# A change to a kernel

A Trainium2 kernel in raw Bass. Each change is traced through the code before it is run; then its result is given, and at the end why.

## The inputs

The reference program's inputs, by name, type and shape:

~~~text
x: float32 [50000, 96]
src: int32 [25000]
dst: int32 [25000]
edge_attr_4: float32 [25000, 4]
edge_attr_96: float32 [25000, 96]
L0_gnn_W_edge: float32 [96, 96]
L0_gnn_b_edge: float32 [96]
L0_gnn_eps: float32 []
L0_gnn_W1: float32 [96, 96]
L0_gnn_b1: float32 [96]
L0_gnn_W2: float32 [96, 96]
L0_gnn_b2: float32 [96]
L1_gnn_W_node: float32 [96, 96]
L1_gnn_b_node: float32 [96]
L1_gnn_g_node: float32 [96]
L1_gnn_beta_node: float32 [96]
L1_gnn_W_edge: float32 [4, 96]
L1_gnn_b_edge: float32 [96]
L1_gnn_g_edge: float32 [96]
L1_gnn_beta_edge: float32 [96]
L1_gnn_W_msg: float32 [288, 96]
L1_gnn_b_msg: float32 [96]
L1_gnn_g_msg: float32 [96]
L1_gnn_beta_msg: float32 [96]
~~~

## The kernel

This version passes the check below. Parts that the changes do not touch are left out, as marked.

~~~python
from contextlib import ExitStack
import concourse.bass as bass
from concourse import mybir
FP32 = mybir.dt.float32
BF16 = mybir.dt.bfloat16
INT32 = mybir.dt.int32
ALU = mybir.AluOpType
ACT = mybir.ActivationFunctionType
AX = mybir.AxisListType
P = 128
NODES, EDGES, C, CE = 50000, 25000, 96, 4
LN_EPS = BN_EPS = 1e-5
G = 4
W = G * P
NT = -(-NODES // W) * G
NG = NT // G
ET = -(-EDGES // P)
EG = ET // G
TILES = NT + 1
DUMP = NT - 1
EDGES_LAST = EDGES - (ET - 1) * P
EW_LAST = EDGES - (EG - 1) * W
NW_LAST = NODES - (NG - 1) * W
assert ET % G == 0 and G == 4 and DUMP * P >= NODES and NG == 2 * EG
C1 = C + 1
DEGREE, ONES, UROWS = C, C + 1, C + 2
ZN = 72
ZW = TILES * C1 // ZN
START = 4
def done(g):
    return g + 1 + START
def ago(g, n):
    return g + 1 + START - n
def landed(turn):
    return 16 * (turn + 1)
def pairs_landed(g, pair=0):
    return 16 * (g * 2 + pair)
class Step:
    def __init__(self, it, pos, unroll, count=None):
        self.it, self.pos, self.unroll, self.count = it, pos, unroll, count
    def group(self, lag):
        return self.it * self.unroll + (self.pos - lag)
    def slot(self, lag, depth=2):
        return (self.pos - lag) % depth
    def turn(self, lag, depth=2):
        return self.it * (self.unroll // depth) + (self.pos - lag) // depth
    def live(self, lag):
        return self.count is None or 0 <= self.group(lag) < self.count
    def last(self, lag):
        return self.count is not None and self.group(lag) == self.count - 1
    def again(self, lag, n=2):
        return self.count is None or self.group(lag) >= n
def run_steps(eng, count, lag, step, unroll):
    first, last = lag // unroll + 1, count // unroll
    for t in range(first * unroll):
        step(Step(t // unroll, t % unroll, unroll, count))
    with eng.Fori(first, last) as it:
        for pos in range(unroll):
            step(Step(it, pos, unroll))
    for t in range(last * unroll, count + lag):
        step(Step(t // unroll, t % unroll, unroll, count))
def settle_waits(eng, mark):
    eng.sem_inc(mark, 1)
class Phase:
    def __init__(self, nc, name):
        self.nc, self.name, self.stack = nc, name, ExitStack()
        self.counts = []
    def __enter__(self):
        self.stack.__enter__()
        return self
    def __exit__(self, *a):
        return self.stack.__exit__(*a)
    def sb(self, name, shape, dt=FP32):
        return self.stack.enter_context(self.nc.sbuf_tensor(f"{self.name}_{name}", shape, dt))
    def ps(self, name, shape, dt=FP32):
        return self.stack.enter_context(self.nc.psum_tensor(f"{self.name}_ps_{name}", shape, dt))
    def sem(self, name):
        return self.stack.enter_context(self.nc.semaphore(f"{self.name}_{name}"))
    def sems(self, name, n=2):
        return [self.sem(f"{name}{i}") for i in range(n)]
    def count(self, name):
        s = self.sem(name)
        self.counts.append(s)
        return s
    def prime(self, eng):
        for s in self.counts:
            eng.sem_inc(s, START)
class Kept:
    pass
def span(start, n):
    return slice(start, start + n) if isinstance(start, int) else bass.ds(start, n)
def tiles(g, n=G):
    return span(g * G, n)
def per_tile(a):
    return a.rearrange("p (t o) -> p t o", o=1).broadcast_to([P, a.shape[1], C])
def edge_phase_0(nc, d, k):
    with Phase(nc, "e0") as ph:
        xs = ph.sb("xs", [P, 4, G, C])
        eaT = ph.sb("eaT", [C1, 2, W])
        ea4T = ph.sb("ea4T", [CE, 2, W])
        dr = ph.sb("dst_row", [P, 2, W], INT32)
        h = ph.sb("h", [P, 2, G, C])
        msg = ph.sb("msg", [P, 2, G, C1])
        efT = ph.sb("efT", [C, 2, W])
        S = ph.sb("same_dst", [P, 2, G, 2 * P])
        tot = ph.sb("tot", [P, 2, G, C1])
        junk = ph.sb("junk", [P, G, 2 * P], BF16)
        first = ph.sb("first_mask", [P, 2, 2 * P])
        bn = ph.sb("bn", [P, 2, 3 * G, 2, 3])
        mean2 = ph.sb("mean2", [P, 2, 3 * G])
        dif = ph.sb("dif", [P, 2, 3 * G])
        sq = ph.sb("squares", [P, 2, 3 * G])
        dif2 = ph.sb("dif2", [P, 2, 3 * G])
        var4 = ph.sb("var4", [P, 2, 3 * G])
        sd = ph.sb("std", [P, 2, 3 * G])
        rs = ph.sb("rstd", [P, 2, 3 * G])
        nb = ph.sb("nbias", [P, 2, G])
        earlier = ph.sb("earlier", [P, 2, G])
        dup = ph.sb("dup", [P, 2, G])
        shift = ph.sb("shift", [P, 2, G])
        srci = ph.sb("src_i", [P, ET], INT32)
        dsti = ph.sb("dst_i", [P, ET], INT32)
        lo = ph.sb("lo", [P, ET], INT32)
        hi = ph.sb("hi", [P, ET], INT32)
        dump = ph.sb("dump_less_row", [P, ET])
        dumpi = ph.sb("dump_i", [P, G], INT32)
        dumpf = ph.sb("dump_f", [P, G])
        gidx = ph.sb("gather_idx", [P, 4, G], INT32)
        sidx = ph.sb("scatter_idx", [P, 2, G], INT32)
        zero = ph.sb("zero", [P, ZW])
        ps_pre = [ph.ps(f"pre{s}", [P, G, C]) for s in range(2)]
        ps_tot = [ph.ps(f"tot{s}", [P, G, C1]) for s in range(2)]
        ps_ef = [ph.ps(f"ef{s}", [C, W]) for s in range(2)]
        const_in, idx_in = ph.sem("const_in"), ph.sem("idx_in")
        zero_made, agg0_zeroed = ph.sem("zero_made"), ph.sem("agg0_zeroed")
        masks_made, masks_filled = ph.sem("masks_made"), ph.sem("masks_filled")
        rows_made, ones_made = ph.sem("rows_made"), ph.sem("ones_made")
        ea_in, ea4_in, dr_in, x_in = (ph.sems(n) for n in ("ea_in", "ea4_in", "dr_in", "x_in"))
        xs_in, scattered = ph.sems("xs_in", 4), ph.sems("scattered")
        gidx_made = ph.count("gidx_made")
        bn_made, halves_made, dif2_made, var_made = (ph.count(n) for n in ("bn_made", "halves_made", "dif2_made", "var_made"))
        std_made, rs_made, nb_made = ph.count("std_made"), ph.count("rs_made"), ph.count("nb_made")
        h_made, msg_made = ph.count("h_made"), ph.count("msg_made")
        S_made, earlier_made, dup_made = ph.count("S_made"), ph.count("earlier_made"), ph.count("dup_made")
        shift_made, srow_made, sidx_made = ph.count("shift_made"), ph.count("srow_made"), ph.count("sidx_made")
        pre_made, ef_made, tot_made = ph.count("pre_made"), ph.count("ef_made"), ph.count("tot_made")
        efr_made, efst_made, tot_out = ph.count("efr_made"), ph.count("efst_made"), ph.count("tot_out")
        pool_mark, dve_mark = ph.sem("pool_mark"), ph.sem("dve_mark")
        xrows = d["x"].rearrange("p t c -> (p t) c")
        aggrows = d["agg0"].rearrange("p t c -> (p t) c")
        LAG = 6
        def steps(eng, step):
            run_steps(eng, EG, LAG, step, 4)
        with nc.Block() as block:
            @block.sync
            def _(sp):
                sp.dma_start(srci[:, :], d["src_col"]).then_inc(idx_in, 16)
                sp.dma_start(dsti[:, :], d["dst_col"]).then_inc(idx_in, 16)
                for to, of in ((k.w_e0[:, :], d["w_e0"]), (k.w_ef[:, :], d["w_ef"]), (k.b_ef[:, :], d["b_ef"]),
                               (k.one_eps[:, :], d["eps"].broadcast_to([P, 1])),
                               (k.w1[:, :], d["w1"]), (k.b1[:, :], d["b1"]), (k.w2[:, :], d["w2"]),
                               (k.w_node[:, :], d["w_node"]), (k.b_node[:, :], d["b_node"]),
                               (k.w_msg[:, :, :], d["w_msg"].rearrange("a i o -> i a o")),
                               (k.b_msg[C:C1, :], d["b_msg"]), (k.bn_gb[:, :], d["bn_gb"])):
                    sp.dma_start(to, of).then_inc(const_in, 16)
                def step(t):
                    if t.live(0):
                        g, s = t.group(0), t.slot(0)
                        sp.wait_ge(ef_made, ago(g, 2))
                        sp.dma_start(ea4T[:, s, :], d["ea4T"][:, span(g * W, W)]).then_inc(ea4_in[s], 16)
                        sp.wait_ge(bn_made, ago(g, 2))
                        sp.dma_start(k.R[:, span(g * 2 * G, 2 * G), :], d["x"][:, span(g * 2 * G, 2 * G), :]).then_inc(x_in[s], 16)
                    if t.live(2):
                        g, s = t.group(2), t.slot(2)
                        sp.wait_ge(pre_made, ago(g, 2))
                        sp.dma_start(eaT[0:C, s, :], d["eaT"][:, span(g * W, W)]).then_inc(ea_in[s], 16)
                        sp.wait_ge(earlier_made, ago(g, 2))
                        sp.dma_start(dr[:, s, :], d["dst_row"][:, span(g * W, W)].broadcast_to([P, W])).then_inc(dr_in[s], 16)
                for t in range(2):
                    step(Step(0, t, 4, EG))
                sp.wait_ge(zero_made, 1)
                flat = d["agg0"].rearrange("p t c -> p (t c)")
                with sp.Fori(0, ZN) as i:
                    sp.dma_start(flat[:, bass.ds(i * ZW, ZW)], zero[:, :]).then_inc(agg0_zeroed, 16)
                sp.dma_start(flat[:, ZN * ZW:TILES * C1], zero[:, 0:TILES * C1 - ZN * ZW]).then_inc(agg0_zeroed, 16)
                for t in range(2, 4):
                    step(Step(0, t, 4, EG))
                with sp.Fori(1, EG // 4) as it:
                    for pos in range(4):
                        step(Step(it, pos, 4))
                for t in range(EG // 4 * 4, EG + 2):
                    step(Step(t // 4, t % 4, 4, EG))
            @block.gpsimd
            def _(pool):
                ph.prime(pool)
                pool.memset(zero[:, :], 0.0).then_inc(zero_made, 1)
                pool.memset(k.ident[:, :], 0.0).then_inc(masks_filled, 1)
                pool.memset(first[:, :, :], 1.0).then_inc(masks_filled, 1)
                pool.memset(msg[:, :, :, C:C1], 1.0).then_inc(ones_made, 1)
                pool.wait_ge(masks_filled, 2)
                pool.affine_select(out=k.ident[:, :], in_=k.ident[:, :], compare_op=ALU.not_equal, fill=1.0,
                                   base=0, pattern=[[-1, P]], channel_multiplier=1).then_inc(masks_made, 1)
                for u in range(2):
                    pool.affine_select(out=first[:, u, :], in_=first[:, u, :], compare_op=ALU.is_gt, fill=0.0,
                                       base=u * P, pattern=[[-1, 2 * P]], channel_multiplier=1).then_inc(masks_made, 1)
                for u in range(2):
                    pool.iota(dumpi[:, u:G:2], pattern=[[0, G // 2]], base=DUMP + u, channel_multiplier=TILES).then_inc(masks_made, 1)
                def gather(t, j):
                    s = t.slot(0, 4)
                    if j == 0:
                        pool.wait_ge(gidx_made, done(t.group(0)))
                        pool.wait_ge(h_made, ago(t.group(0), 4))
                        settle_waits(pool, pool_mark)
                    pool.indirect_dma_start(out=xs[:, s, j, :], out_offset=None, in_=xrows,
                                            in_offset=bass.IndirectOffsetOnAxis(ap=gidx[:, s, j:j + 1], axis=0)).then_inc(xs_in[s], 16)
                def scatter(t, j):
                    g = t.group(6)
                    if j == 0:
                        pool.wait_ge(tot_out, done(g))
                        pool.wait_ge(sidx_made, done(g))
                        if not t.again(6, 1):
                            pool.wait_ge(agg0_zeroed, 16 * (ZN + 1))
                    if j == 2 or j == 0 and t.again(6, 1):
                        for u in range(2):
                            pool.wait_ge(scattered[u], pairs_landed(g, j // 2))
                        settle_waits(pool, pool_mark)
                    pool.indirect_dma_start(out=aggrows, out_offset=bass.IndirectOffsetOnAxis(ap=sidx[:, t.slot(6), j:j + 1], axis=0),
                                            in_=tot[:, t.slot(6), j, :], in_offset=None, compute_op=ALU.add,
                                            bounds_check=P * TILES - 1, oob_is_err=True).then_inc(scattered[j % 2], 16)
                def step(t):
                    for half in range(2):
                        if t.live(6):
                            for j in (2 * half, 2 * half + 1):
                                scatter(t, j)
                        if t.live(0):
                            for j in (2 * half, 2 * half + 1):
                                gather(t, j)
                steps(pool, step)
                for u in range(2):
                    pool.wait_ge(scattered[u], pairs_landed(EG))
            @block.vector
            def _(dve):
                V = nc.vector
                V.memset(eaT[C:C1, :, :], 1.0).then_inc(ones_made, 1)
                dve.wait_ge(idx_in, 32)
                n = 0
                for of, to in ((srci, k.src_row), (dsti, k.dst_row)):
                    V.tensor_scalar(lo[:, :], of[:, :], P - 1, None, ALU.bitwise_and).then_inc(rows_made, 1)
                    V.tensor_scalar(hi[:, :], of[:, :], 7, None, ALU.logical_shift_right).then_inc(rows_made, 1)
                    dve.wait_ge(rows_made, n + 2)
                    V.scalar_tensor_tensor(to[:, :], lo[:, :], float(TILES), hi[:, :], ALU.mult, ALU.add).then_inc(rows_made, 1)
                    n += 3
                    dve.wait_ge(rows_made, n)
                V.tensor_copy(k.dst_f[:, :], dsti[:, :])
                dve.wait_ge(masks_made, 5)
                V.tensor_copy(dumpf[:, :], dumpi[:, :]).then_inc(rows_made, 1)
                dve.wait_ge(rows_made, n + 1)
                V.tensor_tensor(dump[:, :].rearrange("p (g j) -> p g j", j=G),
                                dumpf[:, :].rearrange("p (o j) -> p o j", o=1).broadcast_to([P, EG, G]),
                                k.dst_row[:, :].rearrange("p (g j) -> p g j", j=G), ALU.subtract).then_inc(rows_made, 1)
                dve.wait_ge(const_in, 16 * 12)
                V.tensor_scalar(k.one_eps[:, :], k.one_eps[:, :], 1.0, None, ALU.add)
                V.memset(k.ln_eps[:, :], LN_EPS).then_inc(rows_made, 1)
                dve.wait_ge(rows_made, n + 3)
                def step(t):
                    if t.live(0):
                        V.tensor_copy(gidx[:, t.slot(0, 4), :], k.src_row[:, tiles(t.group(0))]).then_inc(gidx_made, 1)
                    if t.live(3):
                        g, s = t.group(3), t.slot(3)
                        dve.wait_ge(std_made, done(g))
                        V.reciprocal(rs[:, s, :], sd[:, s, :]).then_inc(rs_made, 1)
                        dve.wait_ge(rs_made, done(g))
                        V.scalar_tensor_tensor(nb[:, s, :], mean2[:, s, 0:G], -0.5, rs[:, s, 0:G], ALU.mult, ALU.mult).then_inc(nb_made, 1)
                        V.tensor_scalar(k.mean[:, span(g * 2 * G, 2 * G)], mean2[:, s, G:3 * G], 0.5, None, ALU.mult)
                        V.tensor_scalar(k.rstd[:, span(g * 2 * G, 2 * G)], rs[:, s, G:3 * G], k.one_eps[:, :], None, ALU.mult)
                        dve.wait_ge(efr_made, done(g))
                        V.bn_stats(k.ef_bn[:, span(g, 1), :], efT[:, s, 0:EW_LAST if t.last(3) else W]).then_inc(efst_made, 1)
                    if t.live(5):
                        g, s = t.group(5), t.slot(5)
                        dve.wait_ge(srow_made, done(g))
                        if t.again(5):
                            for u in range(2):
                                dve.wait_ge(scattered[u], pairs_landed(g - 1))
                        settle_waits(dve, dve_mark)
                        V.tensor_copy(sidx[:, s, :], k.scatter_row[:, tiles(g)]).then_inc(sidx_made, 1)
                    if t.live(2):
                        g, s = t.group(2), t.slot(2)
                        dve.wait_ge(x_in[s], landed(t.turn(2)))
                        dve.wait_ge(xs_in[t.slot(2, 4)], 16 * G * (t.turn(2, 4) + 1))
                        for j in range(G):
                            V.bn_stats(bn[:, s, j, :, :], xs[:, t.slot(2, 4), j, :])
                        for j in range(2 * G):
                            last = V.bn_stats(bn[:, s, G + j, :, :], k.R[:, span(g * 2 * G + j, 1), :])
                        last.then_inc(bn_made, 1)
                    if t.live(4):
                        g, s = t.group(4), t.slot(4)
                        dve.wait_ge(dr_in[s], landed(t.turn(4)))
                        dve.wait_ge(tot_made, ago(g, 2))
                        for j in range(G):
                            pair = dr[:, s, (j // 2) * 2 * P:(j // 2 + 1) * 2 * P]
                            last = V.tensor_scalar(S[:, s, j, :], pair, k.dst_f[:, span(g * G + j, 1)], None, ALU.is_equal)
                        last.then_inc(S_made, 1)
                    if t.live(2):
                        g, s = t.group(2), t.slot(2)
                        dve.wait_ge(bn_made, done(g))
                        V.tensor_tensor(mean2[:, s, :], bn[:, s, :, 0, 1], bn[:, s, :, 1, 1], ALU.add)
                        V.tensor_tensor(dif[:, s, :], bn[:, s, :, 0, 1], bn[:, s, :, 1, 1], ALU.subtract)
                        V.tensor_tensor(sq[:, s, :], bn[:, s, :, 0, 2], bn[:, s, :, 1, 2], ALU.add).then_inc(halves_made, 1)
                        dve.wait_ge(halves_made, done(g))
                        V.tensor_tensor(dif2[:, s, :], dif[:, s, :], dif[:, s, :], ALU.mult).then_inc(dif2_made, 1)
                        dve.wait_ge(dif2_made, done(g))
                        V.scalar_tensor_tensor(var4[:, s, :], sq[:, s, :], 4.0 / C, dif2[:, s, :], ALU.mult, ALU.add).then_inc(var_made, 1)
                    if t.live(4):
                        g, s = t.group(4), t.slot(4)
                        for j in range(G):
                            n = (j % 2 + 1) * P
                            at = (j // 2) * 2 * P
                            last = V.scalar_tensor_tensor(junk[:, j, 0:n], dr[:, s, at:at + n], k.dst_f[:, span(g * G + j, 1)],
                                                          first[:, j % 2, 0:n], ALU.is_equal, ALU.mult, accum_out=earlier[:, s, j:j + 1])
                        last.then_inc(earlier_made, 1)
                        dve.wait_ge(earlier_made, done(g))
                        V.tensor_scalar(dup[:, s, :], earlier[:, s, :], 0.0, None, ALU.is_gt).then_inc(dup_made, 1)
                        dve.wait_ge(dup_made, done(g))
                        V.tensor_tensor(shift[:, s, :], dup[:, s, :], dump[:, tiles(g)], ALU.mult).then_inc(shift_made, 1)
                        dve.wait_ge(shift_made, done(g))
                        V.tensor_tensor(k.scatter_row[:, tiles(g)], shift[:, s, :], k.dst_row[:, tiles(g)], ALU.add).then_inc(srow_made, 1)
                steps(dve, step)
            @block.scalar
            def _(act):
                A = nc.scalar
                act.wait_ge(rows_made, 9)
                def step(t):
                    if t.live(4):
                        g, s = t.group(4), t.slot(4)
                        act.wait_ge(pre_made, done(g))
                        act.wait_ge(tot_made, ago(g, 2))
                        A.activation(msg[:, s, :, 0:C], ps_pre[s][:, :, :], ACT.Relu).then_inc(msg_made, 1)
                    if t.live(3):
                        g, s = t.group(3), t.slot(3)
                        act.wait_ge(nb_made, done(g))
                        act.wait_ge(pre_made, ago(g, 2))
                        for j in range(G):
                            last = A.activation(h[:, s, j, :], xs[:, t.slot(3, 4), j, :], ACT.Relu, bias=nb[:, s, j:j + 1], scale=rs[:, s, j:j + 1])
                        last.then_inc(h_made, 1)
                    if t.live(2):
                        g, s = t.group(2), t.slot(2)
                        act.wait_ge(ef_made, done(g))
                        act.wait_ge(efst_made, ago(g, 2))
                        A.activation(efT[:, s, :], ps_ef[s][:, :], ACT.Relu, bias=k.b_ef[:, :]).then_inc(efr_made, 1)
                        act.wait_ge(var_made, done(g))
                        act.wait_ge(rs_made, ago(g, 2))
                        A.activation(sd[:, s, :], var4[:, s, :], ACT.Sqrt, bias=k.ln_eps[:, :], scale=0.25).then_inc(std_made, 1)
                    if t.live(5):
                        g, s = t.group(5), t.slot(5)
                        act.wait_ge(tot_made, done(g))
                        if t.again(5):
                            for u in range(2):
                                act.wait_ge(scattered[u], pairs_landed(g - 1))
                        A.copy(tot[:, s, :, :], ps_tot[s][:, :, :]).then_inc(tot_out, 1)
                steps(act, step)
            @block.tensor
            def _(pe):
                T = nc.tensor
                pe.wait_ge(const_in, 16 * 12)
                pe.wait_ge(masks_made, 5)
                pe.wait_ge(ones_made, 2)
                def step(t):
                    if t.live(4):
                        g, s = t.group(4), t.slot(4)
                        pe.wait_ge(ea_in[s], landed(t.turn(4)))
                        pe.wait_ge(msg_made, ago(g, 2))
                        pe.wait_ge(h_made, done(g))
                        for j in range(G):
                            T.matmul(ps_pre[s][:, j, :], eaT[:, s, j * P:(j + 1) * P], k.w_e0[:, :], start=True, stop=False)
                            last = T.matmul(ps_pre[s][:, j, :], k.ident[:, :], h[:, s, j, :], start=False, stop=True)
                        last.then_inc(pre_made, 1)
                    if t.live(2):
                        g, s = t.group(2), t.slot(2)
                        pe.wait_ge(ea4_in[s], landed(t.turn(2)))
                        pe.wait_ge(efr_made, ago(g, 2))
                        T.matmul(ps_ef[s][:, :], k.w_ef[:, :], ea4T[:, s, :], start=True, stop=True).then_inc(ef_made, 1)
                    if t.live(5):
                        g, s = t.group(5), t.slot(5)
                        pe.wait_ge(S_made, done(g))
                        pe.wait_ge(msg_made, done(g))
                        pe.wait_ge(tot_out, ago(g, 2))
                        for j in range(G):
                            for u in range(2):
                                i = j // 2 * 2 + u
                                last = T.matmul(ps_tot[s][:, j, :], S[:, s, i, (j % 2) * P:(j % 2 + 1) * P], msg[:, s, i, :],
                                                start=(u == 0), stop=(u == 1))
                        last.then_inc(tot_made, 1)
                steps(pe, step)
def node_phase(nc, d, k):
    with Phase(nc, "n0") as ph:
# ... lines 396 to 404 left out
        h1 = ph.sb("h1", [P, 4, G, C])
        zero = ph.sb("zero", [P, 2 * G, C])
        efmv = ph.sb("ef_mean_var", [C, 2])
        efsd = ph.sb("ef_std", [C, 1])
# ... lines 409 to 424 left out
        LAG = 11
        def steps(eng, step):
            run_steps(eng, NG, LAG, step, 4)
        with nc.Block() as block:
            @block.sync
            def _(sp):
                sp.wait_ge(zero_made, 1)
                sp.dma_start(d["agg1"][:, NT:TILES, :], zero[:, 0:TILES - NT, :]).then_inc(agg1_zeroed, 16)
                sp.dma_start(d["h1"][:, NT:TILES, :], zero[:, 0:TILES - NT, :]).then_inc(agg1_zeroed, 16)
                def step(t):
                    if t.live(11):
                        g, s = t.group(11), t.slot(11, 4)
                        sp.wait_ge(h1_made[t.slot(11)], t.turn(11) + 1)
                        sp.dma_start(d["h1"][:, tiles(g), :], h1[:, s, :, :]).then_inc(h1_out[s], 16)
                    if t.live(0):
                        g, s = t.group(0), t.slot(0, 4)
                        sp.wait_ge(T_made, ago(g, 4))
                        sp.dma_start(agg[:, s, :, :], d["agg0"][:, tiles(g), :]).then_inc(agg_in[s], 16)
                        if t.pos % 2 == 0:
                            sp.dma_start(d["agg1"][:, tiles(g, 2 * G), :], zero[:, :, :]).then_inc(agg1_zeroed, 16)
                    if t.live(5):
                        g, s = t.group(5), t.slot(5)
                        sp.wait_ge(hhT_made, done(g))
                        sp.dma_start(d["uT"][DEGREE:UROWS, span(g * W, W)], hhT[DEGREE:UROWS, s, :]).then_inc(rows_out[s], 16)
# ... lines 449 to 455 left out
            def _(pool):
                ph.prime(pool)
                for out in h1_out + rows_out:
                    pool.sem_inc(out, 16)
                pool.memset(zero[:, :, :], 0.0).then_inc(zero_made, 1)
                def step(t):
                    if t.live(2):
                        g, s = t.group(2), t.slot(2, 4)
                        pool.wait_ge(h0_made, done(g))
                        pool.wait_ge(agg_in[s], landed(t.turn(2, 4)))
                        pool.tensor_tensor(agg[:, s, :, 0:C], h0[:, t.slot(2), :, :], agg[:, s, :, 0:C], ALU.add).then_inc(hh_made, 1)
                    if t.live(0):
                        g, s = t.group(0), t.slot(0)
                        pool.wait_ge(hh_made, ago(g, 2))
                        pool.tensor_tensor(h0[:, s, :, :], k.R[:, tiles(g), :], per_tile(k.mean[:, tiles(g)]), ALU.subtract).then_inc(less_made, 1)
                    if t.live(10) and not t.slot(10):
                        g, s = t.group(10), t.slot(10)
                        pool.wait_ge(relu_made, done(g))
                        pool.wait_ge(rs_made, done(g))
                        pool.tensor_tensor(h1[:, t.slot(10, 4), :, :], h1[:, t.slot(10, 4), :, :], per_tile(rs[:, s, :]), ALU.mult).then_inc(h1_made[s], 1)
                steps(pool, step)
            @block.scalar
            def _(act):
                A = nc.scalar
# ... lines 480 to 482 left out
                def step(t):
                    if t.live(9):
                        g, s = t.group(9), t.slot(9)
                        act.wait_ge(nm_made, done(g))
                        act.wait_ge(rs_made, ago(g, 2))
                        A.activation(sd[:, s, :], mv[:, s, :, 1], ACT.Sqrt, bias=k.ln_eps[:, :]).then_inc(std_made, 1)
                        act.wait_ge(h1_out[t.slot(9, 4)], landed(t.turn(9, 4)))
                        for j in range(G):
                            last = A.activation(h1[:, t.slot(9, 4), j, :], k.R[:, span(g * G + j, 1), :], ACT.Relu, bias=nm[:, s, j:j + 1])
                        last.then_inc(relu_made, 1)
                    if t.live(4):
                        g, s = t.group(4), t.slot(4)
                        act.wait_ge(T_made, done(g))
                        act.wait_ge(w1_made, ago(g, 2))
                        act.wait_ge(rows_out[s], landed(t.turn(4)))
                        A.copy(hhT[0:C1, s, :], ps_T[s][:, :]).then_inc(hhT_made, 1)
                    if t.live(6):
                        g, s = t.group(6), t.slot(6)
                        act.wait_ge(w1_made, done(g))
                        act.wait_ge(w2_made, ago(g, 2))
                        A.activation(r1T[0:C, s, :], ps_1[s][:, :], ACT.Relu, bias=k.b1[:, :]).then_inc(r1_made, 1)
                steps(act, step)
            @block.vector
            def _(dve):
                V = nc.vector
# ... lines 508 to 522 left out
                def step(t):
                    if t.live(8):
                        g, s = t.group(8), t.slot(8)
                        dve.wait_ge(w2_made, done(g))
                        V.tensor_tensor(k.R[:, tiles(g), :], ps_2[s][:, :, :], k.R[:, tiles(g), :], ALU.add).then_inc(x1_made, 1)
                    if t.live(1):
                        g, s = t.group(1), t.slot(1)
                        dve.wait_ge(less_made, done(g))
                        V.scalar_tensor_tensor(h0[:, s, :, :], h0[:, s, :, :], 0.0, per_tile(k.rstd[:, tiles(g)]), ALU.max, ALU.mult).then_inc(h0_made, 1)
                    if t.live(8):
                        g, s = t.group(8), t.slot(8)
                        dve.wait_ge(x1_made, done(g))
                        settle_waits(dve, dve_mark)
                        for j in range(G):
                            last = V.bn_stats(bn[:, s, j, :], k.R[:, span(g * G + j, 1), :])
                        last.then_inc(bn_made, 1)
                    if t.live(10):
                        g, s = t.group(10), t.slot(10)
                        dve.wait_ge(std_made, done(g))
                        if t.again(10):
                            dve.wait_ge(h1_made[s], t.turn(10))
                        V.reciprocal(rs[:, s, :], sd[:, s, :]).then_inc(rs_made, 1)
                    if t.live(8):
                        g, s = t.group(8), t.slot(8)
                        dve.wait_ge(bn_made, done(g))
                        dve.wait_ge(relu_made, ago(g, 2))
                        settle_waits(dve, dve_mark)
                        for j in range(G):
                            last = V.bn_aggr(mv[:, s, j, :], bn[:, s, j, :])
                        last.then_inc(mv_made, 1)
                    if t.live(10) and t.slot(10):
                        g, s = t.group(10), t.slot(10)
                        dve.wait_ge(relu_made, done(g))
                        dve.wait_ge(rs_made, done(g))
                        V.tensor_tensor(h1[:, t.slot(10, 4), :, :], h1[:, t.slot(10, 4), :, :], per_tile(rs[:, s, :]), ALU.mult).then_inc(h1_made[s], 1)
                    if t.live(8):
                        g, s = t.group(8), t.slot(8)
                        dve.wait_ge(mv_made, done(g))
                        V.tensor_scalar(nm[:, s, :], mv[:, s, :, 0], -1.0, None, ALU.mult).then_inc(nm_made, 1)
                steps(dve, step)
            @block.tensor
            def _(pe):
                T = nc.tensor
# ... lines 566 to 568 left out
                def step(t):
                    if t.live(7):
                        g, s = t.group(7), t.slot(7)
                        pe.wait_ge(r1_made, done(g))
                        pe.wait_ge(x1_made, ago(g, 2))
                        for j in range(G):
                            last = T.matmul(ps_2[s][:, j, :], r1T[:, s, j * P:(j + 1) * P], k.w2[:, :], start=True, stop=True)
                        last.then_inc(w2_made, 1)
                    if t.live(3):
                        g, s = t.group(3), t.slot(3)
                        pe.wait_ge(hh_made, done(g))
                        pe.wait_ge(hhT_made, ago(g, 2))
                        for j in range(G):
                            last = T.transpose(ps_T[s][:, j * P:(j + 1) * P], agg[:, t.slot(3, 4), j, :], k.ident[:, :])
                        last.then_inc(T_made, 1)
                    if t.live(5):
                        g, s = t.group(5), t.slot(5)
                        pe.wait_ge(hhT_made, done(g))
                        pe.wait_ge(r1_made, ago(g, 2))
                        T.matmul(ps_1[s][:, :], k.w1[:, :], hhT[0:C, s, :], start=True, stop=True).then_inc(w1_made, 1)
                steps(pe, step)
def edge_phase_1(nc, d, k):
    with Phase(nc, "e1") as ph:
# ... lines 592 to 599 left out
        S = ph.sb("same_dst", [P, 2, G, 2 * P])
# ... lines 601 to 627 left out
        LAG = 4
        def steps(eng, step):
            run_steps(eng, EG, LAG, step, 4)
        with nc.Block() as block:
            @block.sync
            def _(sp):
                def step(t):
                    if t.live(2):
                        for v in range(2):
                            u = t.group(2) * 2 + v
                            sp.wait_ge(uT_made, done(u))
                            sp.dma_start(d["uT"][0:C, span(u * W, W)], uT[:, v, :]).then_inc(uT_out[v], 16)
                    if t.live(0):
                        g, s = t.group(0), t.slot(0)
                        for v in range(2):
                            u = g * 2 + v
                            sp.wait_ge(hT_made, ago(u, 2))
                            sp.dma_start(h1[:, v, :, :], d["h1"][:, tiles(u), :]).then_inc(h1_in[v], 16)
                        sp.wait_ge(ef_made, ago(g, 2))
                        sp.dma_start(ea4T[:, s, :], d["ea4T"][:, span(g * W, W)]).then_inc(ea4_in[s], 16)
                        sp.wait_ge(S_made, ago(g, 2))
                        sp.dma_start(dr[:, s, :], d["dst_row"][:, span(g * W, W)].broadcast_to([P, W])).then_inc(dr_in[s], 16)
                steps(sp, step)
                for v in range(2):
                    sp.wait_ge(uT_out[v], landed(EG))
            @block.gpsimd
            def _(pool):
# ... lines 655 to 659 left out
                def gather(t, j):
                    g, s = t.group(0), t.slot(0, 4)
                    if j == 0:
                        pool.wait_ge(gidx_made, done(g))
                        pool.wait_ge(s_made, ago(g, 4))
                        pool.wait_ge(d_made, ago(g, 4))
                        settle_waits(pool, pool_mark)
                    for v, (to, got) in enumerate(((hs, hs_in), (hd, hd_in))):
                        pool.indirect_dma_start(out=to[:, s, j, :], out_offset=None, in_=hrows,
                                                in_offset=bass.IndirectOffsetOnAxis(ap=gidx[:, s, v, j:j + 1], axis=0)).then_inc(got[s], 16)
                def scatter(t, j):
                    g = t.group(4)
                    if j == 0:
                        pool.wait_ge(tot_out, done(g))
                        pool.wait_ge(sidx_made, done(g))
                    if j == 2 or j == 0 and t.again(4, 1):
                        for u in range(2):
                            pool.wait_ge(scattered[u], pairs_landed(g, j // 2))
                        settle_waits(pool, pool_mark)
                    pool.indirect_dma_start(out=aggrows, out_offset=bass.IndirectOffsetOnAxis(ap=sidx[:, t.slot(4), j:j + 1], axis=0),
                                            in_=tot[:, t.slot(4), j, :], in_offset=None, compute_op=ALU.add,
                                            bounds_check=P * TILES - 1, oob_is_err=True).then_inc(scattered[j % 2], 16)
                def step(t):
                    for half in range(2):
                        if t.live(0):
                            for j in (2 * half, 2 * half + 1):
                                gather(t, j)
                        if t.live(4):
                            for j in (2 * half, 2 * half + 1):
                                scatter(t, j)
                steps(pool, step)
                for u in range(2):
                    pool.wait_ge(scattered[u], pairs_landed(EG))
            @block.vector
            def _(dve):
                V = nc.vector
                V.memset(efT[C:C1, :], 1.0).then_inc(ones_made, 1)
                def indices(t):
                    g, s = t.group(0), t.slot(0, 4)
                    if t.again(0, 4):
                        dve.wait_ge(hs_in[s], 16 * G * t.turn(0, 4))
                        dve.wait_ge(hd_in[s], 16 * G * t.turn(0, 4))
                        settle_waits(dve, dve_mark)
                    V.tensor_copy(gidx[:, s, 0, :], k.src_row[:, tiles(g)])
                    V.tensor_copy(gidx[:, s, 1, :], k.dst_row[:, tiles(g)]).then_inc(gidx_made, 1)
                def step(t):
                    if t.live(0):
                        indices(t)
                    if t.live(2):
                        g, s = t.group(2), t.slot(2)
                        dve.wait_ge(d_made, done(g))
                        dve.wait_ge(m_made, ago(g, 1))
                        V.tensor_copy(hdT[:, :], ps_d[:, :]).then_inc(dT_out, 1)
                    if t.live(1):
                        for v in range(2):
                            u = t.group(1) * 2 + v
                            dve.wait_ge(hT_made, done(u))
                            dve.wait_ge(u_made, ago(u, 2))
                            V.tensor_copy(h1T[:, v, :], ps_hT[:, :]).then_inc(hT_out, 1)
                    if t.live(2):
                        dve.wait_ge(dr_in[s], landed(t.turn(2)))
                        dve.wait_ge(tot_made, ago(g, 2))
                        for j in range(G):
                            pair = dr[:, s, (j // 2) * 2 * P:(j // 2 + 1) * 2 * P]
                            last = V.tensor_scalar(S[:, s, j, :], pair, k.dst_f[:, span(g * G + j, 1)], None, ALU.is_equal)
                        last.then_inc(S_made, 1)
                    if t.live(3):
                        g, s = t.group(3), t.slot(3)
                        if t.again(3):
                            for u in range(2):
                                dve.wait_ge(scattered[u], pairs_landed(g - 1))
                        settle_waits(dve, dve_mark)
                        V.tensor_copy(sidx[:, s, :], k.scatter_row[:, tiles(g)]).then_inc(sidx_made, 1)
                    if t.live(1):
                        for v in range(2):
                            u = t.group(1) * 2 + v
                            dve.wait_ge(uT_made, done(u))
                            settle_waits(dve, dve_mark)
                            V.bn_stats(k.u_bn[:, span(u, 1), :], uT[:, v, 0:NW_LAST if v and t.last(1) else W]).then_inc(ubn_made, 1)
# ... lines 739 to 742 left out
            def _(act):
                A = nc.scalar
                def step(t):
                    if t.live(3):
                        g, s = t.group(3), t.slot(3)
                        act.wait_ge(m_made, done(g))
                        act.wait_ge(tot_made, ago(g, 2))
                        A.activation(msg[:, s, :, 0:C], ps_m[:, :, :], ACT.Relu).then_inc(msg_made, 1)
                    if t.live(2):
                        g = t.group(2)
                        act.wait_ge(s_made, done(g))
                        act.wait_ge(m_made, ago(g, 1))
                        A.copy(hsT[:, :], ps_s[:, :]).then_inc(sT_out, 1)
                        act.wait_ge(ef_made, done(g))
                        A.activation(efT[0:C, :], ps_ef[:, :], ACT.Relu, bias=k.b_ef[:, :]).then_inc(ef_out, 1)
                    if t.live(3):
                        g, s = t.group(3), t.slot(3)
                        act.wait_ge(tot_made, done(g))
                        if t.again(3):
                            for w in range(2):
                                act.wait_ge(scattered[w], pairs_landed(g - 1))
                        A.copy(tot[:, s, :, :], ps_tot[:, :, :]).then_inc(tot_out, 1)
                    if t.live(1):
                        for v in range(2):
                            u = t.group(1) * 2 + v
                            act.wait_ge(u_made, done(u))
                            act.wait_ge(ubn_made, ago(u, 2))
                            act.wait_ge(uT_out[v], landed(t.group(1)))
                            A.activation(uT[:, v, :], ps_u[:, :], ACT.Relu, bias=k.b_node[:, :]).then_inc(uT_made, 1)
                steps(act, step)
            @block.tensor
            def _(pe):
                T = nc.tensor
# ... lines 776 to 778 left out
                def transposes(to, of, s, made):
                    for j in range(G):
                        last = T.transpose(to[:, j * P:(j + 1) * P], of[:, s, j, :], k.ident[:, :])
                    last.then_inc(made, 1)
                def node_T(t, v):
                    u = t.group(1) * 2 + v
                    pe.wait_ge(h1_in[v], landed(t.group(1)))
                    pe.wait_ge(hT_out, ago(u, 1))
                    transposes(ps_hT, h1, v, hT_made)
                def node_mm(t, v):
                    u = t.group(1) * 2 + v
                    pe.wait_ge(hT_out, done(u))
                    pe.wait_ge(uT_made, ago(u, 1))
                    T.matmul(ps_u[:, :], k.w_node[:, :], h1T[:, v, :], start=True, stop=True).then_inc(u_made, 1)
                def step(t):
                    if t.live(3):
                        g, s = t.group(3), t.slot(3)
                        pe.wait_ge(sT_out, done(g))
                        pe.wait_ge(dT_out, done(g))
                        pe.wait_ge(ef_out, done(g))
                        pe.wait_ge(msg_made, ago(g, 1))
                        for j in range(G):
                            for n, (x, w) in enumerate(((hsT, k.w_msg[:, 0, :]), (hdT, k.w_msg[:, 1, :]), (efT, k.w_ef_msg[:, :]))):
                                last = T.matmul(ps_m[:, j, :], x[:, j * P:(j + 1) * P], w, start=(n == 0), stop=(n == 2))
                        last.then_inc(m_made, 1)
                    if t.live(2):
                        g, s = t.group(2), t.slot(2, 4)
                        pe.wait_ge(hs_in[s], 16 * G * (t.turn(2, 4) + 1))
                        pe.wait_ge(sT_out, ago(g, 1))
                        transposes(ps_s, hs, s, s_made)
                        pe.wait_ge(hd_in[s], 16 * G * (t.turn(2, 4) + 1))
                        pe.wait_ge(dT_out, ago(g, 1))
                        transposes(ps_d, hd, s, d_made)
                        pe.wait_ge(ea4_in[t.slot(2)], landed(t.turn(2)))
                        pe.wait_ge(ef_out, ago(g, 1))
                        T.matmul(ps_ef[:, :], k.w_ef[:, :], ea4T[:, t.slot(2), :], start=True, stop=True).then_inc(ef_made, 1)
                    if t.live(1):
                        node_T(t, 0)
                    if t.live(3):
                        g, s = t.group(3), t.slot(3)
                        pe.wait_ge(msg_made, done(g))
                        for j in range(G):
                            r = EDGES_LAST if j == G - 1 and t.last(3) else P
                            last = T.matmul(ps_gram[:, :], msg[0:r, s, j, 0:C], msg[0:r, s, j, :], start=False, stop=(r < P))
                        if t.last(3):
                            last.then_inc(gram_made, 1)
                        pe.wait_ge(S_made, done(g))
                        pe.wait_ge(tot_out, ago(g, 1))
                        for j in range(G):
                            for u in range(2):
                                i = j // 2 * 2 + u
                                last = T.matmul(ps_tot[:, j, :], S[:, s, i, (j % 2) * P:(j % 2 + 1) * P], msg[:, s, i, 0:C],
                                                start=(u == 0), stop=(u == 1))
                        last.then_inc(tot_made, 1)
                    if t.live(1):
                        node_T(t, 1)
                        for v in range(2):
                            node_mm(t, v)
                steps(pe, step)
def final_phase(nc, d, k):
    with Phase(nc, "f") as ph:
# ... lines 840 to 858 left out
        SETUP = 9
        LAG = 5
        def steps(eng, step):
            run_steps(eng, NG, LAG, step, 4)
        with nc.Block() as block:
            @block.sync
            def _(sp):
                def step(t):
                    if t.live(0):
                        g, s = t.group(0), t.slot(0, 4)
                        sp.wait_ge(y_made, ago(g, 4))
                        sp.dma_start(agg[:, s, :, :], d["agg1"][:, tiles(g), :]).then_inc(agg_in[s], 16)
                        sp.wait_ge(ps_made, ago(g, 4))
                        sp.dma_start(uT[:, s, :], d["uT"][:, span(g * W, W)]).then_inc(uT_in[s], 16)
                steps(sp, step)
            @block.gpsimd
            def _(pool):
                ph.prime(pool)
                for out in y_out:
                    pool.sem_inc(out, 16)
                def step(t):
                    if t.live(4):
                        g, s = t.group(4), t.slot(4, 4)
                        pool.wait_ge(sum_made, done(g))
                        pool.wait_ge(scaled, done(g))
                        pool.tensor_tensor(y[:, s, :, :], y[:, s, :, :], agg[:, s, :, :], ALU.add).then_inc(y_made, 1)
                steps(pool, step)
            @block.vector
            def _(dve):
                V = nc.vector
                n = 0
                def settle(ins):
                    nonlocal n
                    n += 1
                    ins.then_inc(setup, 1)
                    dve.wait_ge(setup, n)
# ... lines 895 to 914 left out
                def step(t):
                    if t.live(3):
                        g, s = t.group(3), t.slot(3, 4)
                        dve.wait_ge(ps_made, done(g))
                        dve.wait_ge(y_out[s], landed(t.turn(3, 4)))
                        V.tensor_tensor(y[:, s, :, :], ps_y[t.slot(3)][:, :, :], k.R[:, tiles(g), :], ALU.add).then_inc(sum_made, 1)
                    if t.live(2):
                        g, s = t.group(2), t.slot(2, 4)
                        dve.wait_ge(agg_in[s], landed(t.turn(2, 4)))
                        V.tensor_tensor(agg[:, s, :, :], agg[:, s, :, :], a_rows, ALU.mult).then_inc(scaled, 1)
                steps(dve, step)
            @block.scalar
            def _(act):
                A = nc.scalar
                act.wait_ge(setup, 4)
                A.activation(sd[:, :], st[:, :, 1], ACT.Sqrt, bias=k.ln_eps[0:C, :]).then_inc(std_made, 1)
                def step(t):
                    if t.live(5):
                        g, s = t.group(5), t.slot(5, 4)
                        act.wait_ge(y_made, done(g))
                        act.dma_start(d["out"][:, tiles(g), :], y[:, s, :, :]).then_inc(y_out[s], 16)
                steps(act, step)
                for s in range(4):
                    act.wait_ge(y_out[s], landed(-(-(NG - s) // 4)))
            @block.tensor
            def _(pe):
                T = nc.tensor
# ... lines 942 to 945 left out
                def step(t):
                    if t.live(2):
                        g, s = t.group(2), t.slot(2, 4)
                        pe.wait_ge(uT_in[s], landed(t.turn(2, 4)))
                        pe.wait_ge(sum_made, ago(g, 2))
                        for j in range(G):
                            last = T.matmul(ps_y[t.slot(2)][:, j, :], uT[:, s, j * P:(j + 1) * P], w[:, :], start=True, stop=True)
                        last.then_inc(ps_made, 1)
                steps(pe, step)
def gnn_kernel(nc, d):
    with Phase(nc, "all") as ph:
        k = Kept()
        k.R = ph.sb("x", [P, NT, C])
# ... lines 959 to 978 left out
        k.bn_gb = ph.sb("bn_gb", [C, 6])
        k.ef_bn = ph.sb("ef_bn", [C, EG, 6])
        k.u_bn = ph.sb("u_bn", [C, NG, 6])
        k.gram = ph.sb("gram", [C, C1])
# ... lines 983 to 986 left out
def kernel(x, src, dst, edge_attr_4, edge_attr_96, L0_gnn_W_edge, L0_gnn_b_edge, L0_gnn_eps, L0_gnn_W1, L0_gnn_b1,
           L0_gnn_W2, L0_gnn_b2, L1_gnn_W_node, L1_gnn_b_node, L1_gnn_g_node, L1_gnn_beta_node, L1_gnn_W_edge,
           L1_gnn_b_edge, L1_gnn_g_edge, L1_gnn_beta_edge, L1_gnn_W_msg, L1_gnn_b_msg, L1_gnn_g_msg, L1_gnn_beta_msg):
    import numpy as np
    from concourse import bacc
    from concourse.bass_utils import run_bass_kernel_spmd
    def table(a):
        padded = np.zeros((TILES * P, a.shape[1]), a.dtype)
        padded[:a.shape[0]] = a
        return np.ascontiguousarray(padded.reshape(TILES, P, -1).transpose(1, 0, 2))
    def edges(a, fill):
        padded = np.full(ET * P, fill, np.int32)
        padded[:EDGES] = a
        return padded
    def transposed(a):
        padded = np.zeros((a.shape[1], ET * P), a.dtype)
        padded[:, :EDGES] = np.asarray(a).T
        return padded
    def column(a):
        return np.asarray(a).reshape(-1, 1)
# ... lines 1007 to 1024 left out
    d = {n: nc.dram_tensor(f"in_{n}", a.shape, mybir.dt.from_np(a.dtype), kind="ExternalInput").ap()
         for n, a in arrays.items()}
    d["agg0"] = nc.dram_tensor("agg0", (P, TILES, C1), FP32, kind="Internal").ap()
    d["agg1"] = nc.dram_tensor("agg1", (P, TILES, C), FP32, kind="Internal").ap()
    d["h1"] = nc.dram_tensor("h1", (P, TILES, C), FP32, kind="Internal").ap()
    d["uT"] = nc.dram_tensor("uT", (UROWS, NT * P), FP32, kind="Internal").ap()
    d["out"] = nc.dram_tensor("out", (P, NT, C), FP32, kind="ExternalOutput").ap()
# ... lines 1032 to 1035 left out
~~~

## The check

Each version is built for the chip and then run in the instruction-level simulator with its race detector on. The run must end, and the outputs must be finite and agree with the reference within bounds. A version can fail by a data race, a semaphore race, a deadlock, NaN or inf, wrong values, a read of memory that it has not written, or a refusal by the build. The simulator fills memory that was never written with NaN and refuses most reads of bytes that still belong to an earlier tile.

## Change 1, to the kernel above

~~~diff
--- before.py
+++ after.py
@@ -176,16 +176,18 @@
                         sp.dma_start(eaT[0:C, s, :], d["eaT"][:, span(g * W, W)]).then_inc(ea_in[s], 16)
                         sp.wait_ge(earlier_made, ago(g, 2))
                         sp.dma_start(dr[:, s, :], d["dst_row"][:, span(g * W, W)].broadcast_to([P, W])).then_inc(dr_in[s], 16)
-                for t in range(2):
-                    step(Step(0, t, 4, EG))
+                flat = d["agg0"].rearrange("p t c -> p (t c)")
+                step(Step(0, 0, 4, EG))
+                step(Step(0, 1, 4, EG))
                 sp.wait_ge(zero_made, 1)
-                flat = d["agg0"].rearrange("p t c -> p (t c)")
-                with sp.Fori(0, ZN) as i:
-                    sp.dma_start(flat[:, bass.ds(i * ZW, ZW)], zero[:, :]).then_inc(agg0_zeroed, 16)
+                for t in range(2, 6):
+                    with sp.Fori((t - 2) * ZN // 4, (t - 1) * ZN // 4) as i:
+                        sp.dma_start(flat[:, bass.ds(i * ZW, ZW)], zero[:, :]).then_inc(agg0_zeroed, 16)
+                    step(Step(t // 4, t % 4, 4, EG))
                 sp.dma_start(flat[:, ZN * ZW:TILES * C1], zero[:, 0:TILES * C1 - ZN * ZW]).then_inc(agg0_zeroed, 16)
-                for t in range(2, 4):
-                    step(Step(0, t, 4, EG))
-                with sp.Fori(1, EG // 4) as it:
+                for t in range(6, 8):
+                    step(Step(t // 4, t % 4, 4, EG))
+                with sp.Fori(2, EG // 4) as it:
                     for pos in range(4):
                         step(Step(it, pos, 4))
                 for t in range(EG // 4 * 4, EG + 2):
~~~

### Trace

**Step 1. The diff, hunk by hunk.** There is one hunk, in the sync block of `edge_phase_0`.
- `flat = ...` moves above the first two steps. It is a view of `d["agg0"]`.
- The loop over `range(2)` becomes two literal calls, steps 0 and 1.
- The single `sp.Fori(0, ZN)` becomes four loops with bounds `(t - 2) * ZN // 4` to `(t - 1) * ZN // 4`, each followed by step t for t = 2..5. These touch `agg0`, `zero` and `agg0_zeroed`, plus the loads of `ea4T`, `k.R`, `eaT` and `dr`.
- The tail zero DMA now comes after step 5.
- Steps 6 and 7 are written out, and the main loop starts at 2 instead of 1.

**Step 2. Constants.** NT = 98·4 = 392, TILES = 393, NG = 98, ET = 196, EG = 49. TILES·C1 = 393·97 = 38121. ZW = 38121 // 72 = 529, and 72·529 = 38088, so the tail is 33 columns.

**Step 3. Do the four loops zero every column exactly once?** The bounds are 0..18, 18..36, 36..54 and 54..72. Python parses `(t - 2) * ZN // 4` left to right, so t = 3 gives 72 // 4 = 18. First trip: columns 0..529. Trip i = 18, the first of the second loop: 9522..10051. Last trip i = 71: 37559..38088. The tail covers 38088..38121. There is no gap and no overlap. The source `zero[:, 0:33]` lies inside the 529 columns.

**Step 4. Does the count the scatter waits for still come?** Pool waits `agg0_zeroed` for `16 * (ZN + 1)` = 1168. The increments are 4·18·16 + 16 = 1152 + 16 = 1168. That is the total, so no subset of the DMAs can meet the wait early. No other printed wait uses this semaphore. `zero_made` is still waited for before the first DMA that reads `zero`.

**Step 5. Is every SP step run once and in order?** Steps 0, 1; then 2, 3, 4, 5; then 6, 7; then `Fori(2, 12)` gives 8..47; then `range(48, 51)` gives 48, 49, 50. That is 0..50 once each. The old main loop began at 1 and covered 4..7, which are now unrolled, so nothing runs twice.

**Step 6. Are the indices of the unrolled steps those the loop would give?** Step 4 is `Step(1, 0, 4, 49)`: group(0) = 4, slot(0) = 0; group(2) = 2, slot(2) = (−2) % 2 = 0. Step 5: group(0) = 5, slot 1; group(2) = 3, slot(2) = (1−2) % 2 = 1. Step 7 is pos 3: group(0) = 7, slot 1; group(2) = 5, slot(2) = 1. These match `Step(it=1, pos, 4)`. All these groups are below 49, so `live` is true. In the main loop it = 2, pos = 0 gives group 8, the next one.

**Step 7. Can SP now wait, before the zeroing is complete, on something the scatter must release?** This is the real suspicion. Previously all zero DMAs were issued after step 1; now the tail follows step 5. Pool stops at its step 6, `scatter(t, 0)` for group 0, until 1168 arrives. That comes before the gathers of group 6, while the gathers of groups 0..5 come earlier in Pool's program.

SP step 5 is the furthest. It waits for:
- `ef_made` ≥ ago(5,2) = 8, which is group 3, PE step 5.
- `bn_made` ≥ 8, group 3, DVE step 5.
- `pre_made` ≥ ago(3,2) = 6, group 1, PE step 5.
- `earlier_made` ≥ 6, group 1, DVE step 5.

**Step 8. PE up to those increments.** PE step 5 runs `live(4)` for group 1, then `live(2)` for group 3, and only then `live(5)` for group 0. The first needs `ea_in` of group 1 (SP step 3), `msg_made` ≥ 4 (primed), and `h_made` of group 1 (ACT step 4). The second needs `ea4_in` of group 3 (SP step 3) and `efr_made` of group 1 (ACT step 3). No total and no scatter is needed.

**Step 9. DVE up to its step 5.** `live(3)` on group 2 needs `std_made` of group 2 (ACT step 4) and `efr_made` of group 2. `live(5)` on group 0 needs `srow_made` of group 0 (DVE step 4); `t.again(5)` is 0 >= 2, false, so `scattered` is not waited for. `live(2)` on group 3 needs `x_in` of group 3 (SP step 3) and the gathers of group 3 (Pool step 3, which needs `h_made` ≥ 4, primed). `live(4)` on group 1 needs `dr_in` of group 1 (SP step 3) and `tot_made` ≥ ago(1,2) = 4, primed. Nothing asks for a scatter.

**Step 10. ACT up to its step 4.** `live(4)` on group 0 needs `pre_made` of group 0 (PE step 4) and `tot_made` ≥ 3, primed. `live(3)` on group 1 needs `nb_made` of group 1 (DVE step 4) and `pre_made` ≥ 4, primed. `live(2)` on group 2 needs `ef_made` of group 2 (PE step 4), `var_made` of group 2 (DVE step 4), and `efst_made` and `rs_made` of group 0 (DVE step 3). PE step 4 takes `ea_in` of group 0 and `ea4_in` of group 2, both from SP step 2, and `h_made` of group 0 from ACT step 3. DVE step 4 takes loads from SP steps 2 and earlier, since `dr` of group 0 comes at SP step 2.

The chain therefore always reaches back to an SP step below 5, or to a primed count. SP steps 2..4 ask for still earlier groups: step 4 needs `ef_made` and `bn_made` ≥ 7, group 2. The tail is issued, Pool's step 6 goes on, and no cycle forms. Steps 6 and 7 come after the tail and so cannot hold it back.

**Step 11. Are buffer reuse guards kept?** The body of `step` is untouched: `ea4T` behind `ef_made`, `eaT` behind `pre_made`, `dr` behind `earlier_made`, the `x_in` semaphore turn behind `bn_made`. Each two-slot load semaphore still has its earlier DMA consumed before the next is issued, which respects the Trainium skill's warning on two DMAs in flight sharing a semaphore (DMA page). The zero DMAs write disjoint DRAM columns and read a constant tile, so their new interleaving with loads conflicts with nothing.

**Step 12. Does anything read or add to `agg0` before it is zero?** The first scatter is group 0, j = 0, with `t.again(6, 1)` false, so it takes the 1168 wait. Later scatters follow it in Pool's program. Completion is shown by the semaphore and not by queue order, so the SDMA interleaving does not matter.

**Step 13. Build rules.** `Fori` with a nonzero start is used already by `run_steps` with `first` = 2. The bounds are integers, and the four loops are sequential, not nested. The DMA operand shapes are as before. No memory is added.

**Step 14. Weighing.** No fault was found. The riskiest new placement is the last zero DMA behind SP step 5's waits; it closes because Pool blocks on `agg0_zeroed` only at `t.live(6)`, and group 0 and 1 consumers skip `scattered` through `t.again(5)`. The forecast is that the version passes.

Verdict before the run: it passes the check (chance of passing: 95 in 100).

### Result

The version passed the check.

## Why change 1 passed

A near version deadlocked:

~~~text
DeadlockException: Deadlock detected!
simulate(): machine quiescent with 5 timeline(s) still parked — deadlock:
  Core 0: SP waits for DVE, DVE waits for PL, PL waits for SP.
  The program has branches, so an instruction said to be still to come may never run.
  Core 0: SP is stuck at I-190 (DMACopy, kernel.py:172): e0_bn_made (Sem123) is 9 and must be >= 10. DVE I-1144 (BNStats, kernel.py:293) would add 1, but comes 14 instructions after I-1129, where DVE is stuck; 7 more instructions would add to it.
[cut]
~~~

From that version to this one:

~~~diff
--- before.py
+++ after.py
@@ -181,9 +181,11 @@
                 step(Step(0, 1, 4, EG))
                 sp.wait_ge(zero_made, 1)
-                for t in range(2, 8):
-                    with sp.Fori((t - 2) * ZN // 6, (t - 1) * ZN // 6) as i:
+                for t in range(2, 6):
+                    with sp.Fori((t - 2) * ZN // 4, (t - 1) * ZN // 4) as i:
                         sp.dma_start(flat[:, bass.ds(i * ZW, ZW)], zero[:, :]).then_inc(agg0_zeroed, 16)
                     step(Step(t // 4, t % 4, 4, EG))
                 sp.dma_start(flat[:, ZN * ZW:TILES * C1], zero[:, 0:TILES * C1 - ZN * ZW]).then_inc(agg0_zeroed, 16)
+                for t in range(6, 8):
+                    step(Step(t // 4, t % 4, 4, EG))
                 with sp.Fori(2, EG // 4) as it:
                     for pos in range(4):
~~~

The tail zero DMA must be issued before SP waits on anything that needs a scatter. Pool holds group 0's first scatter until `agg0_zeroed` reaches 1168; the loops supply 1152 and the tail the last 16. That rule comes from the code, and the message confirms it.

The first SP step that needs a scatter is step 7. It waits `bn_made` ≥ `ago(7, 2)` = 10, which is group 5, made in DVE step 7. Earlier in that DVE step, `live(5)` handles group 2. There `t.again(5)` is first true, so DVE waits `scattered` at `pairs_landed(1)` = 32, which is group 0's scatter.

The near version ran `range(2, 8)` with the tail after step 7. Its message shows SP stuck with `e0_bn_made` at 9, needing 10, and the cycle SP, DVE, PL. DVE is stuck at I-1129, before the BNStats I-1144. The message does not print that wait; likely it is the `scattered` one, and Pool's is likely `agg0_zeroed`.

Here the loop is `range(2, 6)` and the tail precedes `for t in range(6, 8)`. SP step 5 asks `bn_made` only for ≥ 8, group 3, and no scatter gates that or its other three waits.

On a chip. No chip run of this version is shown, and a pass in the simulator leaves that open.

The trace in hindsight. The forecast was right. Steps 7 to 10 decided it: SP step 5 waits for 8, 8, 6 and 6, and the producers in PE step 5, DVE step 5 and ACT step 4 ask for no scatter, because `t.again(5)` is false for groups 0 and 1. Recounted, the bounds 0, 18, 36, 54, 72, the 33-column tail, the total 1168 and the step order 0..50 hold. The trace did not name step 7 as the first SP step that would close the cycle; it noted only that steps 6 and 7 follow the tail. The result settles the doubt of step 7 for the simulator. No step rested on left-out lines.

To carry over. When DMAs that complete a semaphore count are spread among a queue's pipeline steps, find the first of that queue's waits that depends on something the engine blocked on the count does only after that blocked wait (here a scatter), and check that the last DMA is issued before it.
